# A change to a kernel

A Trainium2 kernel in raw Bass. Each change is traced through the code before it is run; then its result is given, and at the end why.

## The inputs

The reference program's inputs, by name, type and shape:

~~~text
L0_attn_x: float32 [4, 1024, 256]
L0_attn_Wq: float32 [1024, 256]
L0_attn_Wk: float32 [1024, 256]
L0_attn_Wv: float32 [1024, 256]
L0_attn_Wout: float32 [256, 1024]
L0_attn_betas: float32 [1, 16, 1, 64]
L0_ffn_w_gate: float32 [704, 256]
L0_ffn_w_up: float32 [704, 256]
L0_ffn_w_down: float32 [256, 704]
L0_c: float32 [4, 256]
L0_wmod: float32 [256, 1536]
L1_attn_W_q: float32 [256, 256]
L1_attn_b_q: float32 [256]
L1_attn_W_k: float32 [256, 256]
L1_attn_b_k: float32 [256]
L1_attn_W_v: float32 [256, 256]
L1_attn_b_v: float32 [256]
L1_attn_W_o: float32 [256, 256]
L1_attn_b_o: float32 [256]
L1_ffn_w_gate: float32 [704, 256]
L1_ffn_w_up: float32 [704, 256]
L1_ffn_w_down: float32 [256, 704]
L1_c: float32 [4, 256]
L1_wmod: float32 [256, 1536]
~~~

## The kernel

This version passes the check below. Parts that the changes do not touch are left out, as marked.

~~~python
import concourse.bass as bass
from concourse import mybir
from contextlib import ExitStack
import numpy as np
f32 = mybir.dt.float32
bf16 = mybir.dt.bfloat16
i32 = mybir.dt.int32
ALU = mybir.AluOpType
ACT = mybir.ActivationFunctionType
AXX = mybir.AxisListType.X
D = 256
KT = D // 128
NB = 4
T = 1024
NS = T // 128
# ... lines 16 to 22 left out
XB, HB = D // 16, FF // 16
# ... lines 24 to 28 left out
EXACT = float(np.float32((1 / 6 / SIXTH) ** 2))
# ... lines 30 to 32 left out
    def up(self, by=1):
        self.n += by
        return by
class Turns:
    def __init__(self, banks):
        self.banks, self.n, self.freed, self.of = banks, 0, {}, {}
    def take(self, key, sem, value):
        at = self.n % len(self.banks)
        self.n += 1
        self.of[key] = self.banks[at], self.freed.get(at)
        self.freed[at] = (sem, value)
# ... lines 44 to 49 left out
def build(nc, A, out):
    top = ExitStack()
    with top:
        def alloc(ctx, name, shape, dt=f32):
            return ctx.enter_context(nc.sbuf_tensor(name, shape, dt))
        made = {}
        def sem(name):
            if name not in made:
                made[name] = top.enter_context(nc.semaphore(name))
            return made[name]
        g = Shared()
        g.nc, g.A, g.alloc, g.sem, g.top = nc, A, alloc, sem, top
        g.PSUM = top.enter_context(nc.psum_tensor("PSUM", [128, 8, 512], f32))
        g.banks = [g.PSUM[:, n, :] for n in range(8)]
# ... lines 64 to 66 left out
        g.IDENT = alloc(top, "IDENT", [128, 128])
# ... lines 68 to 71 left out
        g.dve, g.dves = Count(), sem("dve_own")
        g.act, g.acts = Count(), sem("act_own")
        g.pool, g.pools = Count(), sem("pool_own")
# ... lines 75 to 84 left out
        second, constants, inputs = top.enter_context(ExitStack()), top.enter_context(ExitStack()), ExitStack()
# ... lines 86 to 120 left out
def load(g, W0):
    A, X = g.A, g.X
    s_x = [g.sem(f"x_in{s}") for s in range(NS)]
    s_id = g.sem("ident_in")
    xs = A["x"].rearrange("(b s p) d -> s p b d", b=NB, p=128)
    with g.nc.Block() as block:
        @block.sync
        def _(sp):
            for s in range(0, NS, 2):
                sp.dma_start(X[:, s * NB:(s + 1) * NB, :], xs[s]).then_inc(s_x[s], 16)
            load_modulation_sync(g, sp, 0)
            for w in "vq":
                sp.dma_start(W0[w][:, :, :], A[f"w{w}0"].rearrange("(t p) n -> p t n", p=128)).then_inc(g.w_in, 16)
        @block.gpsimd
        def _(pool):
            pool.dma_start(g.IDENT[:, :], A["ident"]).then_inc(s_id, 16)
        @block.scalar
        def _(act):
            for s in range(1, NS, 2):
                act.dma_start(X[:, s * NB:(s + 1) * NB, :], xs[s]).then_inc(s_x[s], 16)
            load_modulation_scalar(g, act, 0)
            act.dma_start(W0["k"][:, :, :], A["wk0"].rearrange("(t p) n -> p t n", p=128)).then_inc(g.w_in, 16)
            act.dma_start(W0["o"][:, :, :], A["wo0"].rearrange("(t p) n -> p t n", p=128)).then_inc(g.w_in, 16)
        @block.vector
        def _(dve):
            dve.wait_ge(s_id, 16)
            for s in range(NS):
                dve.wait_ge(s_x[s], 16)
                for b in range(NB):
                    moments(g, dve, s * NB + b).then_inc(g.dves, g.dve.up())
            dve.wait_ge(g.dves, g.dve.n)
# ... lines 152 to 154 left out
        ST = g.alloc(ctx, f"ST{layer}", [128, KT * NB])
# ... lines 156 to 161 left out
        turns = Turns(range(8))
# ... lines 163 to 227 left out
DK = 64
# ... lines 229 to 231 left out
def segment_attention(g, W):
    nc, A, X, MV, RS, IDENT, MODR, MODC = g.nc, g.A, g.X, g.MV, g.RS, g.IDENT, g.MODR, g.MODC
    WO = W["o"]
    with ExitStack() as ctx:
        def alloc(name, shape, dt=f32):
            return g.alloc(ctx, name, shape, dt)
        XN = alloc("XN", [128, 2, D])
        HT = alloc("HT", [128, KT, 2, 128])
        QT = alloc("QT", [128, NH, 128])
        KB = alloc("KB", [128, NH, 2, 128])
# ... lines 242 to 251 left out
        PT = alloc("PT", [128, 2, 4, 128])
# ... lines 253 to 259 left out
        ATTT = SKT[:, :, :].rearrange("p (a c) t -> p a c t", a=2)
        MEM = alloc("MEM", [128, 2, NH, DK + 1])
        NEW = alloc("NEW", [128, NH, DK + 1])
        MP = alloc("MP", [128, NH, 2, DK])
# ... lines 264 to 271 left out
        s_pk, s_tv, s_pq, s_ts, s_qk, s_tr, s_mm, s_xt, s_qs, s_sl, s_dm, s_pv, s_bt, s_am, s_y = (
            g.sem("a_" + n) for n in ("keys", "v_turned", "queries", "sk_turned", "scores", "p_turned", "new_mem", "x_turned", "q_sums",
                                      "selected", "z_spread", "values", "attended", "mem_read", "product"))
# ... lines 275 to 280 left out
        s_vg, s_nr, s_dg, s_mem, s_r, s_selc = (g.sem("a_" + n) for n in ("v_gated", "weights", "z_diag", "mem_added", "x_added", "sel_copied"))
# ... lines 282 to 285 left out
        turns = Turns(range(6))
# ... lines 287 to 289 left out
        for it in range(NIT):
# ... lines 291 to 309 left out
        def bank(kind, it, n):
            return g.banks[turns.of[kind, it, n][0]]
# ... lines 312 to 315 left out
        with nc.Block() as block:
# ... lines 317 to 326 left out
                def take(kind, it, n):
                    at, freed = turns.of[kind, it, n]
                    if freed:
                        pe.wait_ge(*freed)
                    return g.banks[at]
# ... lines 332 to 557 left out
            def _(dve):
                def normalize(it):
                    for half, slot in enumerate(slots(it + 1)):
                        done = dve.tensor_scalar(XN[:, half, :], X[:, slot, :], MV[:, slot, 0:1], RS[:, slot:slot + 1], ALU.subtract, ALU.mult)
                    done.then_inc(s_xn, 1)
# ... lines 563 to 578 left out
                for it in range(NIT):
                    for n in range(4):
                        src = key_view(bank("pk", it, n))
                        cols = slice(n * 32, n * 32 + 32)
# ... lines 583 to 599 left out
                    for step in range(13):
                        if step < 8:
                            view = bank("qk", it, step)[:, :].rearrange("p (n k) -> p n k", k=128)
# ... lines 603 to 621 left out
                        for kind, n in between(it, step):
# ... lines 623 to 648 left out
                            elif kind == "mp":
# ... lines 650 to 652 left out
                                for half in range(2):
                                    sl = slice(64 * half, 64 * half + 64)
                                    done = dve.tensor_tensor(MP[sl, 8 * n:8 * n + 8, half, :], ps[sl, :].rearrange("p (h v) -> p h v", v=DK), MEM[sl, it % 2, 8 * n:8 * n + 8, 0:DK], ALU.mult)
# ... lines 656 to 693 left out
def scale_of(g, dve, src, blocks, small, freed=None):
# ... lines 695 to 697 left out
    dve.tensor_reduce(sc, by_block(src), AXX, ALU.max, apply_absolute_value=True).then_inc(g.dves, g.dve.up())
# ... lines 699 to 709 left out
def feed_forward(g, layer, out=None):
    nc, A, X, MV, RS, IDENT, MODR, PSUM = g.nc, g.A, g.X, g.MV, g.RS, g.IDENT, g.MODR, g.PSUM
    lo, hi = layer * NPAIR, layer * NPAIR + NPAIR
    with ExitStack() as ctx:
        def alloc(name, shape, dt=f32):
            return g.alloc(ctx, f"F{name}{layer}", shape, dt)
        def sem(name):
            return g.sem("f_" + name)
        WGU = [alloc("WG", [128, KT, FF]), alloc("WU", [128, KT, FF])]
        WD = alloc("WD", [128, FT, D])
# ... lines 720 to 723 left out
        XM = alloc("XM", [128, 2, 2, D])
        XN, TX, AX, XQ = (alloc(n, [128, 2 * D]) for n in ("XN", "TX", "AX", "XQ"))
        XQT = alloc("XQT", [128, 2, KT, 2, 128])
        HH, HQ, HQT, SIL, TH, AH = (alloc(n, [128, FT * D]) for n in ("HH", "HQ", "HQT", "SIL", "TH", "AH"))
        SX = alloc("SX", [128, 4 * XB])
        SH = alloc("SH", [128, 4 * HB])
        NMR = alloc("NMR", [128, NT])
        SW = [alloc(f"SW{n}", [128, 2 * FT * XB]) for n in range(3)]
        NAT, WT = [HH, HQ, HQT], [SIL, TH, AH]
# ... lines 733 to 747 left out
        turns = Turns(range(8))
# ... lines 749 to 753 left out
        with nc.Block() as block:
# ... lines 755 to 771 left out
            def _(pe):
# ... lines 773 to 812 left out
                for n in range(3):
                    pe.wait_ge(w_q, layer * 3 + n + 1)
                    row = D if n < 2 else FF
                    for c in range(3):
                        at, freed = turns.of[n, c]
# ... lines 818 to 835 left out
            def _(act):
                def normalize(P):
                    if P >= lo + 2:
                        act.wait_ge(s_mod, P - 1)
                    for e in range(2):
                        t = 2 * (P - lo) + e
                        done = act.activation(XM[:, P % 2, e, :], X[:, t, :], ACT.Identity, bias=NMR[:, t:t + 1], scale=RS[:, t:t + 1])
                    done.then_inc(s_xn, 1)
# ... lines 844 to 872 left out
                def copy_weight(n):
                    for c in range(3):
                        ps = g.banks[turns.of[n, c][0]]
                        act.wait_ge(w_x, layer * 9 + n * 3 + c + 1)
                        for a in range(2):
                            if n < 2:
                                t = 2 * c + a
                                width = min(128, FF - t * 128)
                                done = act.activation(WGU[n][:, :, t * 128:t * 128 + width], ps[:, a * 256:(a + 1) * 256].rearrange("p (k c) -> p k c", k=KT)[:, :, 0:width], ACT.Copy, scale=EXACT)
                            else:
                                k = 2 * c + a
                                rows = min(128, FF - k * 128)
                                done = act.activation(WD[0:rows, k, :], ps[0:rows, a * 256:(a + 1) * 256], ACT.Copy, scale=EXACT)
# ... lines 886 to 920 left out
            def _(dve):
# ... lines 922 to 959 left out
                def scale_weight(n):
                    src = NAT[n][:, 0:blocks[n] * 16]
# ... lines 962 to 964 left out
                def round_weight(n):
                    dve.wait_ge(w_t, layer * 3 + n + 1)
                    src = NAT[n][:, 0:blocks[n] * 16]
# ... lines 968 to 1012 left out
            def _(pool):
# ... lines 1014 to 1018 left out
                def quantize_h(P):
# ... lines 1020 to 1022 left out
                    for e in range(2):
                        done = pool.tensor_tensor(by_block(HQ[:, e * FT * 128:e * FT * 128 + FF]), by_block(AH[:, e * FF:(e + 1) * FF]), spread(SH[:, e * HB:(e + 1) * HB], HB), ALU.mult)
                    done.then_inc(s_hq, 1)
                quantize_x(lo)
                for n in range(3):
                    nb = blocks[n]
                    pool.wait_ge(w_s, layer * 3 + n + 1)
                    pool.tensor_tensor(by_block(NAT[n][:, 0:nb * 16]), by_block(NAT[n][:, 0:nb * 16]), spread(SW[n][:, 0:nb], nb), ALU.mult).then_inc(w_q, 1)
# ... lines 1031 to 1035 left out
DH = D // NH
G = 4
NG = NH // G
GROUPS = NB * NG
QCH = 512
CAUSAL_SCALE = DH ** -0.5
PIECES = [(j, w, mt) for j in range(2) for w in "qk" for mt in range(2)]
# ... lines 1043 to 1050 left out
def load_causal_scalar(g, e):
    e.dma_start(g.C1["WV1"][:, :, :], g.A["wv1"].rearrange("(t p) n -> p t n", p=128)).then_inc(g.w_in, 16)
    e.dma_start(g.C1["BV"][:, :], g.A["bv1"].rearrange("(o d) -> o d", o=1).to_broadcast([128, D])).then_inc(g.w_in, 16)
    e.dma_start(g.C1["SIN"][:, :], g.A["sin"]).then_inc(g.w_in, 16)
def causal_attention(g, constants):
    VA = g.VAO[:, 1:NB + 1, :].rearrange("p b (s h v) -> p b s h v", s=NS, h=NH)
    AO = g.VAO[:, 0:NB, 0:NS * D].rearrange("p b (g s n) -> p b g s n", g=NG, s=NS)
    parts = {w: g.nc.dram_tensor(f"{w}_parts", [NB * D, 3, T], bf16, kind="Internal").ap() for w in "qk"}
    causal_projections(g, VA, parts)
    constants.close()
    causal_core(g, VA, AO, parts)
    causal_output(g, AO)
def causal_projections(g, VA, parts):
    nc, X, MV, RS = g.nc, g.X, g.MV, g.RS
    WQK, WV, BQK, BV, COS, SIN = (g.C1[n] for n in ("WQK", "WV1", "BQK", "BV", "COS", "SIN"))
    with ExitStack() as tmp:
        XN = g.alloc(tmp, "XN1", [128, 4, D])
        HT = [g.alloc(tmp, f"HT1{n}", [128, KT, QCH]) for n in range(2)]
        TA, TB, RO, RE = (g.alloc(tmp, f"T{n}1", [128, 2, QCH]) for n in "ABRE")
        PARTS = g.alloc(tmp, "PARTS", [128, 2, 3, QCH], bf16)
        s_p, s_xt, s_pv = (g.sem("b_" + n) for n in ("projected", "x_turned", "values"))
        s_t, s_re, s_lo, s_xn, s_v, s_one = (g.sem("b_" + n) for n in ("turned", "rest", "low", "x_normed", "v_ready", "ones"))
        s_ro, s_hi, s_mi, s_ht = (g.sem("b_" + n) for n in ("rotated", "high", "mid", "h_ready"))
        s_st = [g.sem(f"b_stored{n}") for n in range(2)]
        turns = Turns(range(8))
# ... lines 1076 to 1087 left out
        def bank(*key):
            return g.banks[turns.of[key][0]]
        with nc.Block() as block:
            @block.sync
            def _(sp):
                for n in range(4 * 2 * NB):
                    j, w, mt = PIECES[n % 8]
                    row = (n // 8) * D + mt * 128
                    sp.wait_ge(s_lo, n + 1)
                    sp.dma_start(parts[w][row:row + 128, :, j * QCH:(j + 1) * QCH], PARTS[:, n % 2, :, :]).then_inc(s_st[n % 2], 16)
                for n in range(2):
                    sp.wait_ge(s_st[n], 16 * 4 * NB)
            @block.tensor
            def _(pe):
                def take(*key):
                    at, freed = turns.of[key]
                    if freed:
                        pe.wait_ge(*freed)
                    return g.banks[at]
                def turn_x(hs):
                    pe.wait_ge(s_xn, hs + 1)
                    for k in range(KT):
                        ps = take("ht", hs, k)
                        for q in range(4):
                            mm = pe.transpose(ps[:, q * 128:(q + 1) * 128], XN[:, q, k * 128:(k + 1) * 128], g.IDENT[:, :])
# ... lines 1113 to 1115 left out
                for n in range(4 * 2 * NB):
                    hs = n // 4
                    j, w, mt = PIECES[n % 8]
                    if n % 4 == 0:
                        pe.wait_ge(s_ht, hs * 2 + 2)
                    for ab in range(2):
                        ps = take("p", n, ab)
                        c0 = (2 * "qk".index(w) + ab) * D + mt * 128
                        for k in range(KT):
                            mm = pe.matmul(ps[:, :], WQK[:, k, c0:c0 + 128], HT[j][:, k, :], start=(k == 0), stop=(k == KT - 1))
# ... lines 1126 to 1128 left out
                    if n % 4 == 3:
                        for q in range(4):
# ... lines 1131 to 1134 left out
                            if q % 2:
                                mm.then_inc(s_pv, 1)
            @block.scalar
            def _(act):
                def columns(hs):
                    b, j = hs // 2, hs % 2
                    for k in range(KT):
                        act.wait_ge(s_xt, hs * 2 + k + 1)
                        if hs >= 2 and k == 0:
                            act.wait_ge(s_pv, (hs - 1) * 2)
                        act.activation(HT[j][:, k, :], bank("ht", hs, k)[:, :], ACT.Identity, bias=g.MODC[:, 0, k, b:b + 1], scale=g.MODC[:, 1, k, b:b + 1]).then_inc(s_ht, 1)
                def middle(n):
                    act.wait_ge(s_re, n + 1)
                    act.activation(PARTS[:, n % 2, 1, :], RE_[:, n % 2, :], ACT.Copy).then_inc(s_mi, 1)
                RE_ = RE
                columns(0)
                for n in range(4 * 2 * NB):
# ... lines 1152 to 1157 left out
                    act.activation(PARTS[:, n % 2, 0, :], RO[:, n % 2, :], ACT.Copy).then_inc(s_hi, 1)
# ... lines 1159 to 1163 left out
            def _(dve):
                def normalize(hs):
                    if hs:
                        dve.wait_ge(s_xt, hs * 2)
                    b, j = hs // 2, hs % 2
                    for q in range(4):
                        slot = (4 * j + q) * NB + b
                        done = dve.tensor_scalar(XN[:, q, :], X[:, slot, :], MV[:, slot, 0:1], RS[:, slot:slot + 1], ALU.subtract, ALU.mult)
                    done.then_inc(s_xn, 1)
                def rest(n):
                    dve.wait_ge(s_hi, n + 1)
                    dve.tensor_tensor(RE[:, n % 2, :], RO[:, n % 2, :], PARTS[:, n % 2, 0, :], ALU.subtract).then_inc(s_re, 1)
                def low(n):
                    dve.wait_ge(s_mi, n + 1)
                    dve.tensor_tensor(PARTS[:, n % 2, 2, :], RE[:, n % 2, :], PARTS[:, n % 2, 1, :], ALU.subtract).then_inc(s_lo, 1)
                normalize(0)
                dve.memset(g.VAO[:, :, :], 1.0).then_inc(s_one, 1)
                dve.wait_ge(g.w_in, 96)
                dve.wait_ge(s_one, 1)
                for n in range(4 * 2 * NB):
                    hs = n // 4
                    j, w, mt = PIECES[n % 8]
                    for ab in range(2):
                        to, tab, col = (TA, TB)[ab], (COS, SIN)[ab], (2 * "qk".index(w) + ab) * 2 + mt
                        dve.wait_ge(s_p, n * 2 + ab + 1)
                        if n >= 2:
                            dve.wait_ge(s_ro, n - 1)
                        dve.scalar_tensor_tensor(to[:, n % 2, :], bank("p", n, ab)[:, :], BQK[:, col:col + 1], tab[:, j * QCH:(j + 1) * QCH], ALU.add, ALU.mult).then_inc(s_t, 1)
                        if n % 4:
                            (rest, low)[ab](n - 1)
                    if n % 4 == 1 and hs + 1 < 2 * NB:
                        normalize(hs + 1)
                    if n % 4 == 3:
                        rest(n)
                        low(n)
                        for q in range(4):
                            dve.wait_ge(s_pv, hs * 2 + q // 2 + 1)
                            done = dve.tensor_tensor(VA[:, n // 8, 4 * j + q, :, 0:DH], bank("v", hs, q // 2)[:, (q % 2) * D:(q % 2 + 1) * D].rearrange("p (h v) -> p h v", v=DH),
                                                     BV[:, :].rearrange("p (h v) -> p h v", v=DH), ALU.add)
                            if q % 2:
                                done.then_inc(s_v, 1)
            @block.gpsimd
            def _(pool):
                for n in range(4 * 2 * NB):
                    pool.wait_ge(s_t, n * 2 + 2)
                    if n >= 2:
# ... lines 1210 to 1287 stand in the diff
                def load(gr):
                    for w in "qk":
                        for at, part in enumerate(PART_ROWS[w]):
                            row = (gr // NG) * D + (gr % NG) * G * DH
# ... lines 1292 to 1463 stand in the diff
        WO = g.alloc(ctx, "WO1", [128, KT, D])
        BO = g.alloc(ctx, "BO1", [128, D])
        AC = g.alloc(ctx, "AC", [128, 2, D])
        AT = g.alloc(ctx, "AT", [128, 2, D])
        YB = g.alloc(ctx, "YB", [128, 2, D])
        s_w, s_at, s_wo = (g.sem("o_" + n) for n in ("weights_in", "turned", "product"))
        s_ac, s_ae, s_yb, s_yg, s_rx = (g.sem("o_" + n) for n in ("att_copied", "att_turned", "biased", "gated", "x_added"))
        turns = Turns(range(8))
        for t in range(NT):
            turns.take(("at", t), s_ae, t + 1)
            turns.take(("wo", t), s_yb, t + 1)
        with nc.Block() as block:
            @block.sync
            def _(sp):
                sp.dma_start(WO[:, :, :], A["wo1"].rearrange("(t p) n -> p t n", p=128)).then_inc(s_w, 16)
            @block.scalar
            def _(act):
                act.dma_start(BO[:, :], A["bo1"].rearrange("(o d) -> o d", o=1).to_broadcast([128, D])).then_inc(s_w, 16)
                for t in range(NT):
                    c = t % 2
                    if t >= 2:
                        act.wait_ge(s_at, t - 1)
                    act.activation(AC[:, c, :].rearrange("p (g n) -> p g n", g=NG), AO[:, t % NB, :, t // NB, :], ACT.Copy).then_inc(s_ac, 1)
                    act.wait_ge(s_at, t + 1)
                    if t >= 2:
                        act.wait_ge(s_wo, t - 1)
                    act.activation(AT[:, c, :], g.banks[turns.of["at", t][0]][:, 0:D], ACT.Copy).then_inc(s_ae, 1)
            @block.tensor
            def _(pe):
                pe.wait_ge(s_w, 32)
                for t in range(NT):
                    c = t % 2
                    at, freed = turns.of["at", t]
                    if freed:
                        pe.wait_ge(*freed)
                    pe.wait_ge(s_ac, t + 1)
                    for k in range(KT):
                        mm = pe.transpose(g.banks[at][:, k * 128:(k + 1) * 128], AC[:, c, k * 128:(k + 1) * 128], g.IDENT[:, :])
                    mm.then_inc(s_at, 1)
                    at, freed = turns.of["wo", t]
                    if freed:
                        pe.wait_ge(*freed)
                    pe.wait_ge(s_ae, t + 1)
                    for k in range(KT):
                        mm = pe.matmul(g.banks[at][:, 0:D], AT[:, c, k * 128:(k + 1) * 128], WO[:, k, :], start=(k == 0), stop=(k == KT - 1))
                    mm.then_inc(s_wo, 1)
            @block.vector
            def _(dve):
                dve.wait_ge(s_w, 32)
                for t in range(NT):
# ... lines 1514 to 1517 left out
                    dve.tensor_tensor(YB[:, c, :], g.banks[turns.of["wo", t][0]][:, 0:D], BO[:, :], ALU.add).then_inc(s_yb, 1)
                    if t:
                        dve.wait_ge(s_rx, t)
                        moments(g, dve, t - 1).then_inc(g.dves, g.dve.up())
                dve.wait_ge(s_rx, NT)
                moments(g, dve, NT - 1).then_inc(g.dves, g.dve.up())
                dve.wait_ge(g.dves, g.dve.n)
            @block.gpsimd
            def _(pool):
                for t in range(NT):
                    c = t % 2
                    pool.wait_ge(s_yb, t + 1)
                    pool.tensor_tensor(YB[:, c, :], YB[:, c, :], MODR[:, t % NB, 0, :], ALU.mult).then_inc(s_yg, 1)
                    pool.wait_ge(s_yg, t + 1)
                    pool.tensor_tensor(X[:, t, :], X[:, t, :], YB[:, c, :], ALU.add).then_inc(s_rx, 1)
def lay_out(inputs):
# ... lines 1534 to 1540 left out
    for l in range(2):
        a[f"wg{l}"], a[f"wu{l}"], a[f"wd{l}"] = (c(g[f"L{l}_ffn_w_{n}"]) for n in ("gate", "up", "down"))
# ... lines 1543 to 1546 left out
    quad, part, hl, half = (n.reshape(-1) for n in np.indices((4, 4, 4, 2)))
    col = np.arange(128) // 64
    a["sel"] = c(((part[:, None, None] < 3) & ((4 * quad + hl)[:, None, None] == np.arange(NH)[None, :, None])
                  & (half[:, None, None] == col[None, None, :])).reshape(128, -1).astype(np.float32))
    a["qsums"] = c(((hl[None, None, :32] == np.arange(4)[None, :, None]) & (half[None, None, :32] == col[:, None, None])).reshape(128, -1).astype(np.float32))
    a["keep"] = c(-np.stack([part >= 1, part >= 2], axis=1).astype(np.float32))
# ... lines 1553 to 1567 left out
def kernel(**inputs):
# ... lines 1569 to 1572 left out
    A = {n: nc.dram_tensor(f"in_{n}", a.shape, mybir.dt.from_np(a.dtype), kind="ExternalInput").ap() for n, a in arrays.items()}
# ... lines 1574 to 1577 left out
~~~

## The check

Each version is built for the chip and then run in the instruction-level simulator with its race detector on. The run must end, and the outputs must be finite and agree with the reference within bounds. A version can fail by a data race, a semaphore race, a deadlock, NaN or inf, wrong values, a read of memory that it has not written, or a refusal by the build. The simulator fills memory that was never written with NaN and refuses most reads of bytes that still belong to an earlier tile.

## Change 1, to the kernel above

~~~diff
--- before.py
+++ after.py
@@ -1210,78 +1210,86 @@
                         pool.wait_ge(s_re, n - 1)
                     pool.tensor_tensor(RO[:, n % 2, :], TA[:, n % 2, :], TB[:, n % 2, :], ALU.add).then_inc(s_ro, 1)
 def max_units():
-    units = [(0, [0, 1, 2, 3], 0, 128, 0), (1, [0, 1], 0, 256, 0), (1, [2, 3], 0, 256, 0)]
-    units += [(t, [h], 0, (t + 1) * 128, 0) for t in (2, 3) for h in range(G)]
-    for t in range(4, NS):
-        for h in range(G):
-            units += [(t, [h], 0, 512, 0), (t, [h], 512, (t - 3) * 128, 1)]
-    return units
+    units = [(0, [0, 1, 2, 3]), (1, [0, 1, 2, 3])]
+    units += [(t, [h, h + 1]) for t in (2, 3) for h in (0, 2)]
+    return units + [(t, [h]) for t in range(4, NS) for h in range(G)]
 UNITS = max_units()
+NU = len(UNITS)
 STEPS = [(j, kt) for j in range(2) for kt in range(4 * j + 4)]
 NST = len(STEPS)
+LEAD = 1.3
 def width_of(j, kt):
     return min(QCH, QCH * (j + 1) - kt * 128)
-def filling():
-    plan, at, cols, done = {}, 0, 0, 0
-    total = sum(len(u[1]) * u[3] for u in UNITS)
-    every = sum(width_of(j, kt) for j, kt in STEPS)
-    for n in range(NST + 1):
-        for place, part in ((0, 1), (1, 1.15), (2, 1.3)):
-            if (place < 2 and n == NST) or (place == 2 and n == 0):
-                continue
-            if place == 1:
-                done += width_of(*STEPS[n])
-            plan[n, place] = []
-            while at < len(UNITS) and cols < total * done * part / every:
-                plan[n, place].append(at)
-                cols += len(UNITS[at][1]) * UNITS[at][3]
-                at += 1
-    assert at == len(UNITS)
+def places(t, heads):
+    if t >= 4:
+        return [(0, 0, heads[0], 0, QCH), (1, 0, heads[0], QCH, (t - 3) * 128)]
+    width = (t + 1) * 128
+    each = 4 if t == 0 else 2 if t == 1 else 1
+    return [(a // each, a % each * width, h, 0, width) for a, h in enumerate(heads)]
+def max_plan():
+    stream = [(gr, u) for gr in range(GROUPS) for u in range(NU)]
+    for gr in range(GROUPS):
+        at = stream.index((gr, NU - 1)) + 3
+        stream.insert(at, (gr, None))
+    cost = {u: len(UNITS[u][1]) * (UNITS[u][0] + 1) * 128 for u in range(NU)}
+    cost[None] = 0
+    whole = sum(cost.values())
+    every = G * sum(width_of(j, kt) for j, kt in STEPS)
+    plan, at, cols = {}, 0, 0
+    for gr in range(-1, GROUPS):
+        for n, (j, kt) in enumerate(STEPS):
+            for h in range(G):
+                if gr < 0 and (n, h) != (NST - 1, G - 1):
+                    continue
+                done = gr + 1 if gr < 0 else gr + (sum(G * width_of(*s) for s in STEPS[:n]) + (h + 1) * width_of(j, kt)) / every
+                plan[gr, n, h] = []
+                while at < len(stream) and cols < whole * (done + LEAD):
+                    plan[gr, n, h].append(stream[at])
+                    cols += cost[stream[at][1]]
+                    at += 1
+    assert at == len(stream)
     return plan
 def causal_core(g, VA, AO, parts):
     nc, A, IDENT, PSUM = g.nc, g.A, g.IDENT, g.PSUM
-    NU = len(UNITS)
-    plan = filling()
+    plan = max_plan()
     rows = nc.dram_tensor("max_rows", [2, G * T], bf16, kind="Internal").ap()
     with ExitStack() as tmp:
         def alloc(name, shape, dt=f32):
             return g.alloc(tmp, name, shape, dt)
         ST = {w: [alloc(f"{w}S{n}", [128, G, T], bf16) for n in range(4)] for w in "qk"}
         VB = [alloc(f"VB{n}", [128, NS, G, 32]) for n in range(2)]
-        PT = [[alloc(f"PT{p}{n}", [128, 2, QCH]) for n in range(2)] for p in range(2)]
+        PT = [alloc(f"PT{n}", [128, G, QCH]) for n in range(2)]
         IDB = alloc("IDB", [128, 128], bf16)
         MU, ML = (alloc(f"M{n}", [128, 128], bf16) for n in "UL")
         MXP = alloc("MXP", [128, 2, G, NS])
         NM = alloc("NM1", [32, 2, 128], bf16)
         OS = alloc("OS", [128, QCH])
         RD = alloc("RD", [128, 4, G])
-        main_banks, o_bank = [g.banks[0:2], g.banks[2:4]], g.banks[7]
+        SB, o_bank = g.banks[0:3], g.banks[3]
         s_mask = g.sem("c_mask_in")
         s_ld = [g.sem(f"c_parts_in{n}") for n in range(4)]
         s_nw, s_nr = g.sem("c_rows_out"), g.sem("c_rows_in")
         s_ms, s_mt, s_s, s_pv, s_ot = (g.sem("c_" + n) for n in ("max_scores", "max_turned", "scores", "attended", "out_turned"))
-        s_c, s_mx, s_mc, s_nh, s_nl, s_vb, s_oa = (g.sem("c_" + n) for n in ("constants", "maxima", "max_joined", "row_high", "row_low", "v_ready", "out_ready"))
-        s_e, s_os, s_o = (g.sem("c_" + n) for n in ("exp", "out_copied", "ones"))
-        turns = Turns(range(4, 7))
-        for gr in range(-1, GROUPS):
-            for n in range(NST + 1):
-                for place in range(3):
-                    if gr >= 0 and place == 2 and n and STEPS[n - 1][1] == 4 * STEPS[n - 1][0] + 3:
-                        mine = [("ot", gr, STEPS[n - 1][0])]
-                    else:
-                        mine = []
-                    units = plan.get((n, place), [])
-                    if gr + 1 < GROUPS:
-                        for u in units:
-                            turns.take(("mx", gr + 1, u), s_mx, (gr + 1) * NU + u + 1)
-                            if u == NU - 1:
-                                turns.take(("mt", gr + 1), s_nl, gr + 2)
-                    for key in mine:
-                        turns.take(key, s_oa, gr * 2 + key[2] + 1)
-        def bank(*key):
-            return g.banks[turns.of[key][0]]
-        def diagonal(u):
-            return UNITS[u][4] == (1 if UNITS[u][0] >= 4 else 0)
+        s_c, s_mx, s_nh, s_nl, s_oa = (g.sem("c_" + n) for n in ("constants", "maxima", "row_high", "row_low", "out_ready"))
+        s_e, s_os, s_o, s_vb = (g.sem("c_" + n) for n in ("exp", "out_copied", "ones", "v_ready"))
+        def closes(at):
+            if at < 0 or STEPS[at % NST][1] != 4 * STEPS[at % NST][0] + 3:
+                return None
+            return at // NST * 2 + STEPS[at % NST][0]
+        turns = Turns(range(2))
+        for key in [(-1, NST - 1, G - 1)] + [(gr, n, h) for gr in range(GROUPS) for n in range(NST) for h in range(G)]:
+            for gr, u in plan[key]:
+                if u is None:
+                    turns.take(("mt", gr), s_nl, gr + 1)
+                else:
+                    turns.take(("mx", gr, u), s_mx, gr * NU + u + 1)
+            at = key[0] * NST + key[1]
+            if key[2] == G - 1 and closes(at - 2) is not None:
+                turns.take(("ot", closes(at - 2)), s_oa, closes(at - 2) + 1)
+        turns.take(("ot", 2 * GROUPS - 1), s_oa, 2 * GROUPS)
+        def pair(*key):
+            at = turns.of[key][0]
+            return PSUM[:, 4 + 2 * at:6 + 2 * at, :]
         with nc.Block() as block:
             @block.sync
             def _(sp):
@@ -1292,172 +1300,173 @@
                             sp.dma_start(ST[w][gr % 4][16 * at:16 * at + 16, :, :], parts[w][row:row + G * DH, part:part + 1, :].rearrange("(h r) a t -> r (h a) t", h=G)).then_inc(s_ld[gr % 4], 16)
                 def max_rows(gr):
                     sp.wait_ge(s_nl, gr + 1)
+                    if gr:
+                        sp.wait_ge(s_nr, 16 * gr)
                     sp.dma_start(rows.rearrange("a (r q) -> r a q", q=128), NM[:, :, :]).then_inc(s_nw, 16)
                     sp.wait_ge(s_nw, 16 * (gr + 1))
                     sp.dma_start(ST["q"][gr % 4][96:98, :, :].rearrange("p h q -> p (h q)"), rows).then_inc(s_nr, 16)
-                load(0)
-                load(1)
+                for gr in range(3):
+                    load(gr)
                 max_rows(0)
                 for gr in range(GROUPS):
-                    if gr + 2 < GROUPS:
-                        if gr >= 2:
-                            sp.wait_ge(s_s, (gr - 1) * NST * 2)
-                        load(gr + 2)
+                    if gr + 3 < GROUPS:
+                        if gr:
+                            sp.wait_ge(s_s, gr * NST * G)
+                        load(gr + 3)
                     if gr + 1 < GROUPS:
-                        if gr == 0:
-                            sp.wait_ge(s_nr, 16)
                         max_rows(gr + 1)
             @block.tensor
             def _(pe):
                 def take(*key):
-                    at, freed = turns.of[key]
+                    freed = turns.of[key][1]
                     if freed:
                         pe.wait_ge(*freed)
-                    return g.banks[at]
-                def max_scores(gr, n, place):
-                    for u in plan.get((n, place), []):
-                        t, heads, k0, width, part = UNITS[u]
+                    return pair(*key)
+                def max_scores(key):
+                    for gr, u in plan[key]:
+                        if u is None:
+                            ps = take("mt", gr)
+                            pe.wait_ge(s_mx, (gr + 1) * NU)
+                            pe.transpose(ps[0:32, 0, 0:128], MXP[:, gr % 2, :, :].rearrange("p h t -> p (h t)"), IDENT[:, :]).then_inc(s_mt, 1)
+                            continue
+                        t, heads = UNITS[u]
                         ps = take("mx", gr, u)
                         if u == 0:
                             pe.wait_ge(s_ld[gr % 4], 192 * (gr // 4 + 1))
-                        for a, h in enumerate(heads):
-                            mm = pe.matmul(ps[:, a * width:(a + 1) * width], ST["q"][gr % 4][0:96, h, t * 128:(t + 1) * 128], ST["k"][gr % 4][0:96, h, k0:k0 + width], start=True, stop=True)
-                            if diagonal(u):
-                                mm = pe.matmul(ps[:, (a + 1) * width - 128:(a + 1) * width], IDB[:, :], MU[:, :], start=False, stop=True, skip_group_check=True)
+                        for b, c0, h, k0, width in places(t, heads):
+                            mm = pe.matmul(ps[:, b, c0:c0 + width], ST["q"][gr % 4][0:96, h, t * 128:(t + 1) * 128], ST["k"][gr % 4][0:96, h, k0:k0 + width], start=True, stop=True)
+                            if k0 + width == (t + 1) * 128:
+                                mm = pe.matmul(ps[:, b, c0 + width - 128:c0 + width], IDB[:, :], MU[:, :], start=False, stop=True, skip_group_check=True)
                         mm.then_inc(s_ms, 1)
-                        if u == NU - 1:
-                            ps = take("mt", gr)
-                            pe.wait_ge(s_mc, gr + 1)
-                            pe.transpose(ps[0:32, 0:128], MXP[:, 0, :, :].rearrange("p h t -> p (h t)"), IDENT[:, :]).then_inc(s_mt, 1)
+                def attend(at):
+                    gr, (j, kt) = at // NST, STEPS[at % NST]
+                    N = width_of(j, kt)
+                    off = max(kt * 128, QCH * j) - QCH * j
+                    pe.wait_ge(s_e, at * G + G)
+                    if at % NST == 0:
+                        pe.wait_ge(s_vb, gr + 1)
+                    if kt == 0 and gr * 2 + j:
+                        pe.wait_ge(s_os, gr * 2 + j)
+                    for h in range(G):
+                        mm = pe.matmul(o_bank[32 * h:32 * h + 32, off:off + N], VB[gr % 2][:, kt, h, :], PT[at % 2][:, h, 0:N],
+                                       start=(kt == 0), stop=(kt == 4 * j + 3), skip_group_check=True)
+                    mm.then_inc(s_pv, 1)
+                def turn_out(c):
+                    ps = take("ot", c)
+                    pe.wait_ge(s_os, c + 1)
+                    for q in range(4):
+                        mm = pe.transpose(ps[:, 0, q * 128:(q + 1) * 128], OS[:, q * 128:(q + 1) * 128], IDENT[:, :])
+                    mm.then_inc(s_ot, 1)
                 pe.wait_ge(s_c, 1)
                 pe.wait_ge(s_o, 3)
-                for n in range(NST + 1):
-                    for place in range(3):
-                        max_scores(0, n, place)
+                max_scores((-1, NST - 1, G - 1))
                 for gr in range(GROUPS):
                     pe.wait_ge(s_nr, 16 * (gr + 1))
-                    for n in range(NST + 1):
-                        if n < NST:
-                            j, kt = STEPS[n]
-                            qs, N = max(kt * 128, QCH * j), width_of(j, kt)
-                            at = gr * NST + n
-                            for pr in range(2):
-                                if at:
-                                    pe.wait_ge(s_e, at * 2 + pr - 1)
-                                for a in range(2):
-                                    h, ps = 2 * pr + a, main_banks[pr][a]
-                                    mm = pe.matmul(ps[:, 0:N], ST["k"][gr % 4][0:98, h, kt * 128:(kt + 1) * 128], ST["q"][gr % 4][0:98, h, qs:qs + N], start=True, stop=True)
-                                    if kt >= 4 * j:
-                                        mm = pe.matmul(ps[:, 0:128], IDB[:, :], ML[:, :], start=False, stop=True, skip_group_check=True)
-                                mm.then_inc(s_s, 1)
-                                if gr + 1 < GROUPS and pr == 0:
-                                    max_scores(gr + 1, n, 0)
-                            if gr + 1 < GROUPS:
-                                max_scores(gr + 1, n, 1)
-                        if n:
-                            m = n - 1
-                            pj, pk = STEPS[m]
-                            qs, N = max(pk * 128, QCH * pj), width_of(pj, pk)
-                            off = qs - QCH * pj
-                            pe.wait_ge(s_e, (gr * NST + m) * 2 + 2)
-                            if m == 0:
-                                pe.wait_ge(s_vb, gr + 1)
-                            if pk == 0 and gr * 2 + pj:
-                                pe.wait_ge(s_os, gr * 2 + pj)
-                            for h in range(G):
-                                mm = pe.matmul(o_bank[32 * h:32 * h + 32, off:off + N], VB[gr % 2][:, pk, h, :], PT[h // 2][m % 2][:, h % 2, 0:N],
-                                               start=(pk == 0), stop=(pk == 4 * pj + 3), skip_group_check=True)
-                            mm.then_inc(s_pv, 1)
-                            if gr + 1 < GROUPS:
-                                max_scores(gr + 1, n, 2)
-                            if pk == 4 * pj + 3:
-                                ps = take("ot", gr, pj)
-                                pe.wait_ge(s_os, gr * 2 + pj + 1)
-                                for q in range(4):
-                                    mm = pe.transpose(ps[:, q * 128:(q + 1) * 128], OS[:, q * 128:(q + 1) * 128], IDENT[:, :])
-                                mm.then_inc(s_ot, 1)
+                    for n in range(NST):
+                        j, kt = STEPS[n]
+                        at, qs, N = gr * NST + n, max(kt * 128, QCH * j), width_of(j, kt)
+                        for h in range(G):
+                            u = at * G + h
+                            ps = SB[u % 3]
+                            if u >= 3:
+                                pe.wait_ge(s_e, u - 2)
+                            mm = pe.matmul(ps[:, 0:N], ST["k"][gr % 4][0:98, h, kt * 128:(kt + 1) * 128], ST["q"][gr % 4][0:98, h, qs:qs + N], start=True, stop=True)
+                            if kt >= 4 * j:
+                                mm = pe.matmul(ps[:, 0:128], IDB[:, :], ML[:, :], start=False, stop=True, skip_group_check=True)
+                            mm.then_inc(s_s, 1)
+                            max_scores((gr, n, h))
+                        if at:
+                            attend(at - 1)
+                        if closes(at - 2) is not None:
+                            turn_out(closes(at - 2))
+                attend(GROUPS * NST - 1)
+                turn_out(2 * GROUPS - 1)
             @block.scalar
             def _(act):
+                def copy_out(c):
+                    act.wait_ge(s_pv, (c // 2) * NST + (4, NST)[c % 2])
+                    if c:
+                        act.wait_ge(s_ot, c)
+                    act.activation(OS[:, :], o_bank[:, :], ACT.Copy).then_inc(s_os, 1)
                 for n, m in enumerate(("mask", "maskT")):
                     act.dma_start(OS[:, n * 128:(n + 1) * 128], A[m]).then_inc(s_mask, 16)
                 act.wait_ge(s_c, 1)
-                for gr in range(GROUPS):
-                    for n in range(NST + 1):
-                        if n < NST:
-                            N = width_of(*STEPS[n])
-                            at = gr * NST + n
-                            for pr in range(2):
-                                act.wait_ge(s_s, at * 2 + pr + 1)
-                                if at >= 2:
-                                    act.wait_ge(s_pv, at - 1)
-                                act.activation(PT[pr][n % 2][:, :, 0:N], PSUM[:, 2 * pr:2 * pr + 2, 0:N], ACT.Exp, scale=CAUSAL_SCALE).then_inc(s_e, 1)
-                        if n and STEPS[n - 1][1] == 4 * STEPS[n - 1][0] + 3:
-                            pj = STEPS[n - 1][0]
-                            act.wait_ge(s_pv, gr * NST + n)
-                            if gr * 2 + pj:
-                                act.wait_ge(s_ot, gr * 2 + pj)
-                            act.activation(OS[:, :], o_bank[:, :], ACT.Copy).then_inc(s_os, 1)
+                for at in range(GROUPS * NST):
+                    N = width_of(*STEPS[at % NST])
+                    for h in range(G):
+                        u = at * G + h
+                        act.wait_ge(s_s, u + 1)
+                        if at >= 2 and h == 0:
+                            act.wait_ge(s_pv, at - 1)
+                        act.activation(PT[at % 2][:, h, 0:N], SB[u % 3][:, 0:N], ACT.Exp, scale=CAUSAL_SCALE).then_inc(s_e, 1)
+                    if closes(at - 1) is not None:
+                        copy_out(closes(at - 1))
+                copy_out(2 * GROUPS - 1)
             @block.vector
             def _(dve):
-                def copy_v(gr):
-                    if gr >= 2:
-                        dve.wait_ge(s_pv, NST * (gr - 1))
-                    dve.tensor_copy(VB[gr % 2][:, :, :, 0:DH + 1], VA[:, gr // NG, :, (gr % NG) * G:(gr % NG + 1) * G, :]).then_inc(s_vb, 1)
-                def maxima(gr, n, place):
-                    for u in plan.get((n, place), []):
-                        t, heads, k0, width, part = UNITS[u]
-                        if u == 0 and gr:
-                            dve.wait_ge(s_mt, gr)
-                        dve.wait_ge(s_ms, gr * NU + u + 1)
-                        dve.tensor_reduce(MXP[:, part, heads[0]:heads[-1] + 1, t], bank("mx", gr, u)[:, 0:width * len(heads)].rearrange("p (a k) -> p a k", k=width),
-                                          AXX, ALU.max, negate=True).then_inc(s_mx, 1)
-                        if u == NU - 1:
-                            dve.wait_ge(s_mx, (gr + 1) * NU)
-                            dve.tensor_tensor(MXP[:, 0, :, 4:NS], MXP[:, 0, :, 4:NS], MXP[:, 1, :, 4:NS], ALU.min).then_inc(s_mc, 1)
-                            ps = bank("mt", gr)
+                def maxima(key):
+                    for gr, u in plan[key]:
+                        if u is None:
+                            ps = pair("mt", gr)
                             dve.wait_ge(s_mt, gr + 1)
                             if gr:
-                                dve.wait_ge(s_nr, 16 * gr)
-                            dve.tensor_copy(NM[:, 0, :], ps[0:32, 0:128]).then_inc(s_nh, 1)
+                                dve.wait_ge(s_nw, 16 * gr)
+                            dve.tensor_copy(NM[:, 0, :], ps[0:32, 0, 0:128]).then_inc(s_nh, 1)
                             dve.wait_ge(s_nh, gr + 1)
-                            dve.tensor_tensor(NM[:, 1, :], ps[0:32, 0:128], NM[:, 0, :], ALU.subtract).then_inc(s_nl, 1)
+                            dve.tensor_tensor(NM[:, 1, :], ps[0:32, 0, 0:128], NM[:, 0, :], ALU.subtract).then_inc(s_nl, 1)
+                            continue
+                        t, heads = UNITS[u]
+                        ps = pair("mx", gr, u)
+                        if t == 0:
+                            src = ps[:, 0, :].rearrange("p (a k) -> p a k", k=128)
+                        elif t == 1:
+                            src = ps.rearrange("p b (a k) -> p (b a) k", k=256)
+                        elif t < 4:
+                            src = ps[:, :, 0:(t + 1) * 128]
+                        else:
+                            src = ps.rearrange("p (o b) k -> p o (b k)", o=1)[:, :, 0:(t + 1) * 128]
+                        if u == 0 and gr >= 2:
+                            dve.wait_ge(s_mt, gr - 1)
+                        dve.wait_ge(s_ms, gr * NU + u + 1)
+                        dve.tensor_reduce(MXP[:, gr % 2, heads[0]:heads[-1] + 1, t], src, AXX, ALU.max, negate=True).then_inc(s_mx, 1)
+                def normalize(c):
+                    gr, j = c // 2, c % 2
+                    view = pair("ot", c)[:, 0, :].rearrange("p (q h v) -> p q h v", q=4, h=G)
+                    dve.wait_ge(s_ot, c + 1)
+                    if c:
+                        dve.wait_ge(s_oa, c)
+                    dve.reciprocal(RD[:, :, :], view[:, :, :, DH]).then_inc(g.dves, g.dve.up())
+                    dve.wait_ge(g.dves, g.dve.n)
+                    dve.tensor_tensor(AO[:, gr // NG, gr % NG, 4 * j:4 * j + 4, :].rearrange("p q (h v) -> p q h v", v=DH), view[:, :, :, 0:DH],
+                                      RD[:, :, :].unsqueeze(3).to_broadcast([128, 4, G, DH]), ALU.mult).then_inc(s_oa, 1)
                 dve.wait_ge(s_mask, 32)
                 dve.tensor_copy(IDB[:, :], IDENT[:, :])
                 for n, m in enumerate((MU, ML)):
                     dve.tensor_copy(m[:, :], OS[:, n * 128:(n + 1) * 128])
-                dve.memset(ST["k"][0][96:98, :, :], 1.0)
-                for n in range(2):
-                    done = dve.memset(VB[n][:, :, :, :], 0.0)
-                done.then_inc(s_c, 1)
-                dve.wait_ge(s_c, 1)
-                copy_v(0)
-                for n in range(NST + 1):
-                    for place in range(3):
-                        maxima(0, n, place)
+                dve.memset(ST["k"][0][96:98, :, :], 1.0).then_inc(s_c, 1)
+                maxima((-1, NST - 1, G - 1))
                 for gr in range(GROUPS):
-                    for n in range(NST + 1):
-                        if gr + 1 < GROUPS:
-                            if n < NST:
-                                maxima(gr + 1, n, 0)
-                                maxima(gr + 1, n, 1)
-                            if n == 5:
-                                copy_v(gr + 1)
-                            if n:
-                                maxima(gr + 1, n, 2)
-                        if n and STEPS[n - 1][1] == 4 * STEPS[n - 1][0] + 3:
-                            pj = STEPS[n - 1][0]
-                            view = bank("ot", gr, pj)[:, :].rearrange("p (q h v) -> p q h v", q=4, h=G)
-                            dve.wait_ge(s_ot, gr * 2 + pj + 1)
-                            if gr * 2 + pj:
-                                dve.wait_ge(s_oa, gr * 2 + pj)
-                            dve.reciprocal(RD[:, :, :], view[:, :, :, DH]).then_inc(g.dves, g.dve.up())
-                            dve.wait_ge(g.dves, g.dve.n)
-                            dve.tensor_tensor(AO[:, gr // NG, gr % NG, 4 * pj:4 * pj + 4, :].rearrange("p q (h v) -> p q h v", v=DH), view[:, :, :, 0:DH],
-                                              RD[:, :, :].unsqueeze(3).to_broadcast([128, 4, G, DH]), ALU.mult).then_inc(s_oa, 1)
+                    for n in range(NST):
+                        for h in range(G):
+                            maxima((gr, n, h))
+                        c = closes(gr * NST + n - 2)
+                        if c is not None:
+                            normalize(c)
+                normalize(2 * GROUPS - 1)
             @block.gpsimd
             def _(pool):
+                def copy_v(gr):
+                    if gr >= 2:
+                        pool.wait_ge(s_pv, NST * (gr - 1))
+                    pool.tensor_copy(VB[gr % 2][:, :, :, 0:DH + 1], VA[:, gr // NG, :, (gr % NG) * G:(gr % NG + 1) * G, :]).then_inc(s_vb, 1)
                 for n in range(1, 4):
                     pool.memset(ST["k"][n][96:98, :, :], 1.0).then_inc(s_o, 1)
+                pool.wait_ge(s_o, 3)
+                for n in range(2):
+                    pool.memset(VB[n][:, :, :, :], 0.0).then_inc(g.pools, g.pool.up())
+                pool.wait_ge(g.pools, g.pool.n)
+                for gr in range(GROUPS):
+                    copy_v(gr)
 def causal_output(g, AO):
     nc, A, X, MODR = g.nc, g.A, g.X, g.MODR
     with ExitStack() as ctx:
~~~

### Trace

1. The diff, hunk by hunk.
- `max_units`: 10 + 16 units with parts become 2 + 4 + 16 = 22 units, one per head for t >= 4, spanning two banks through `places`.
- `max_plan` replaces `filling`: a global stream over groups, keyed (gr, n, h), with `LEAD = 1.3` and a `None` entry for the turn of maxima.
- Buffers: `PT` becomes two [128, G, 512] tiles; `MXP` is indexed by `gr % 2` instead of by part; VB, NM, OS, RD keep their shapes.
- Banks: scores 0..2, output 3, pairs 4-5 and 6-7 by `Turns(range(2))`.
- sync: `load` runs three ahead; `max_rows` waits `s_nr`.
- tensor: per-head scores, `attend(at-1)`, `turn_out` two steps late.
- scalar: exp per head, `copy_out` a step late.
- vector: one reduce per unit, NM guarded by `s_nw`, `normalize`; `copy_v` moves to gpsimd with the memsets of VB.

2. Space. Old PT: 4 × 2 × 512 × 4 = 16 KiB; new: 2 × 4 × 512 × 4 = 16 KiB. Nothing else grows, so this closes.

3. Plan. Cost: t=0 512, t=1 1024, t=2,3 two units of 2 × 384 = 768 and 2 × 512 = 1024, but `cost` is `len(heads)*(t+1)*128`, hence 1536 + 2048, and t=4..7 4 × (640+768+896+1024) = 13312. Whole = 18432. `every` = 4 × (512+384+256+128 + 4×512+512+384+256+128) = 4 × 4608 = 18432.
At key (-1, 11, 3), done = 0, limit 1.3 × 18432 = 23961. This takes all of group 0 and units of group 1 until cols >= 23961: 5529 more. Units 0..5 of group 1 sum 5120, unit 6 (640) reaches 5760 and stops. So seven units of group 1 are planned before group 0's scores.

4. Where does `None` land? `index((gr, 21)) + 3`: stream after insertion is ..., (gr,21), (gr+1,0), (gr+1,1), (gr,None), (gr+1,2). For the last group the insert index exceeds the length, so it is appended at the end. Group 0's None lies in the initial key. For group gr+1 the cost total reached at None is (gr+2) × 18432 + 1536, and the limit is 18432 × (done + 1.3), so it falls at done ≈ gr + 0.78 of group gr, before group gr ends. The last group's None: cols equals whole × GROUPS; it is appended while `cols < whole*(done+1.3)`, true as done approaches GROUPS - 0.3. GROUPS = NB × NG = 8 if NH = 8 (D=256, G = 4; `DH+1 <= 32` needs DH < 32, so NH >= 16 gives DH=16; MXP 32 columns = G × NS holds either way). `ST` rows `16 * at` agree with DH = 16: NG = 4, GROUPS = 16. The assertion holds.

5. Does the tensor wait on something later in its own order? At group gr start it waits `s_nr >= 16(gr+1)`, needing `s_nl = gr+1`, i.e. None of gr, planned in group gr-1 or the prelude. Fine. None waits `s_mx >= (gr+1)*NU`; the dve handles unit 21 of gr earlier. Loads in the prelude: `load(0..2)` come before `max_rows(0)`. In group gr, units of gr+1 and, after done passes about gr+0.7, units of gr+2 occur; group gr+2's first unit waits `s_ld[(gr+2)%4] >= 192*(..)`. `load(gr+3)` for gr-loop value gr is issued after `s_s >= gr*NST*G` and max_rows(gr). For group gr+2, `load(gr+2)` is at loop value gr-1, waiting `s_s >= (gr-1)*48`, i.e. scores through group gr-2 done, then issued after `max_rows(gr-1)`. All precede group gr's work. No cycle.

6. Is ST reuse safe? Load(gr+3) overwrites slot (gr-1)%4; readers are scores and max scores of group gr-1. `s_s >= gr*48` covers scores through gr-1, and in PE order max matmuls of gr-1 came earlier. Rows 96:98 of q slot: `max_rows(gr+1)` writes slot (gr+1)%4, previously read by scores of gr-3; load for that slot at loop gr-2 waited `s_s >= (gr-2)*48`, which covers gr-3. Closed. PE matmul completion in order is stated by the Trainium skill's TensorE page.

7. `s_ld` increments: 192 per load is 12 DMAs of 16. Two loads on one slot are ordered by waits: load(gr+4) follows scores of gr, which followed the full 192. Closed. `s_nr`, `s_nw`: max_rows(gr) waits `s_nr >= 16*gr` before writing rows, so the DRAM rows' earlier reader has landed, and `s_nw` has one transfer at a time.

8. NM: written by dve after `s_nw >= 16*gr`, meaning transfers 0..gr-1 from NM have landed, so NM's readers are finished. Deadlock check: dve in None of gr+1 waits `s_nw 16(gr+1)`, sync's `max_rows(gr)` waits `s_nl gr+1` and `s_nr 16*gr`, all earlier. In the loop before max_rows(gr), sync at loop gr-1 waits `s_s >= (gr-1)*48`, scores through gr-2. None of gr+1 sits in group gr. Closed.

9. MXP. Units of gr+2 write `MXP[:, gr%2]` over that of gr; `dve.wait_ge(s_mt, gr-1)` with gr the current index, i.e. mt of gr-2 done. Good. Group 1's early units 0,1 use half 1 before None of 0. All 32 entries written? Heads 0..3 for t=0,1; pairs for t=2,3; each for t>=4. Each t=0 write covers `0:4`. Yes. The transpose input slice [128, 32], output [32,128] fp32: `ps[0:32, 0, 0:128]` fits.

10. Reduce shapes. t=0: `ps[:,0,:]` as (4,128): heads 0..3, fine. t=1: places gives bank a//2, column a%2*256; src "(b a) k" yields 4 × 256, matching. The merged `(b a)` has uniform stride as bank stride is 512. t=2,3: `ps[:, :, 0:w]` is 2 heads; each = 1, bank 0 and 1. t>=4: 512 + (t-3)*128 = (t+1)*128, contiguous over two banks. The TRN2 errata page says one instruction may read several PSUM banks. Output `MXP[:, p, h0:h1+1, t]` is [128, n], matching the reduced [128, n].
The diagonal mask: `k0+width == (t+1)*128`: for t<4 yes; for t>=4 first part 512 = (t+1)*128 never since t+1 >= 5; second yes. For t=0 the four heads share one bank with start=True each: the second head's start clears has_written over the bank, but each head's mask matmul follows directly its own start. The accumulate target columns' bits are set, so it adds. Closed.

11. Turns order: the construction takes at key (gr, n, h) all plan entries, then at h = 3 an "ot" for `closes(at-2)`. PE: max_scores per h, attend, then turn_out. DVE: maxima for all h, then normalize. Order agrees. `closes(at-2)`: `at < 0` returns None. Step closes at STEPS index 3 (c even) and 11 (c odd); at % NST for negative at-2 is guarded. The freed value recorded for each pair: mx s_mx gr*NU+u+1, counts in stream order; mx increments come in that order. mt: s_nl gr+1; ot: s_oa c+1. Right.
Prelude key for `at` in Turns: key[0] = -1 gives at = -12+11 = -1, closes(-3) None. Good.

12. Deadlock around ot: `turn_out(c)` waits `s_os c+1`; act's copy_out(c) is issued at step index closes(at-1), after the exps of that step, which need scores of step at; `turn_out` is at step at+1 in PE order, later. copy_out waits `s_pv` (c//2)*12 + 4 or 12; attends through step closing: attend(at-1) at PE step at. Fine. Attend(at) with kt==0 waits `s_os >= gr*2+j`: the first attend of a new chunk, step s = closing+1, is issued at PE step s+1, after the scores of step s+1. Act before copy_out needs exps of step s = closing+1, whose scores are issued at PE step s. Those precede. copy_out then happens before exps of s+1. PE's scores at s+1: u needs `s_e >= u-2`, i.e. exp u-3. u = 4(s+1)+3 requires exp 4(s+1), which follows copy_out(c), which needs `s_pv` of the closing attend, issued at PE step s, and `s_ot >= c`, from turn_out(c-1) far earlier. No cycle.

13. Score banks: u uses SB[u%3], waits s_e >= u-2, meaning exps 0..u-3 done. Correct. PT[at%2] is written by act at step at after `s_pv >= at-1`, i.e. attends through at-2. Attend(at) waits `s_e >= at*4+4`. Correct. N varies, attend reads 0:N of its own step. `o_bank` attend in row-quadrants: `start=(kt==0)` clears per quadrant; kt=0 has N = 512 for both j (j=0: 512). Later kt accumulate with offset. Fine.

14. OS: act's copy waits `s_ot >= c`, the earlier turn. First copy overwrites masks in OS; act waited `s_c 1`, whose increment is now on the last memset of dve, after the mask copies reading OS, in DVE order. Does s_c cover the copies' completion? Previously it sat on the VB memsets after the same copies on the same queue, unchanged in kind; the Trainium skill describes Vector as strict FIFO. A larger gap follows anyway: OS is first rewritten after the first chunk's scores. IDB, MU, ML are read by PE after `s_c`; the last instruction on the in-order queue is the 4096-element memset of partitions 96:98.

15. The memset of `ST["k"][0][96:98]` starts at partition 96, as before. The pool memsets for slots 1..3 precede `s_o 3`. PE waits both.16. The correction to step 4: the last None needs done > GROUPS - 1.3 = 14.7, which is inside group 14 and so before group 15's wait `s_nr >= 256`. Step 4's "GROUPS - 0.3" was an arithmetic slip. The conclusion stands, and now covers the deadlock question for the last group.

17. Does moving `copy_v` to gpsimd break anything on VAO? AO row b is VA row b-1. `normalize` of group 4b writes AO row b only after `s_ot`, hence `s_os`, `s_pv`, and the attend's `s_vb >= 4b+1`; copies of groups through 4b-1 are thus done. VB: `pool.wait_ge(s_pv, NST*(gr-1))` covers attends through gr-2, the last user of that half. The memsets are ordered before the copies by `pool.wait_ge(g.pools, g.pool.n)`; columns 17..31 remain zero, read only through `s_vb`. Operands are SBUF fp32, legal for gpsimd.

18. RD and the pair view: `normalize` waits `s_oa >= c` before rewriting RD and `g.dves` between reciprocal and product. Each vector instruction has one PSUM tensor input. The scores' banks 0..2, output 3 and pairs 4..7 are disjoint, and two engines meet in a bank only through the listed waits.

19. Weighing. No count, bank, shape or order was found wrong. The riskiest new access is the write of `MXP[:, gr % 2]` two groups ahead while a turn may be pending; `dve.wait_ge(s_mt, gr - 1)` closes it. Next is the late `copy_out` against the next chunk's attend, closed by `pe.wait_ge(s_os, gr * 2 + j)`. The forecast is a pass.

Verdict before the run: it passes the check (chance of passing: 85 in 100).

### Result

The version passed the check. It also gave the right result on a Trainium2 chip.

## Why change 1 passed

A near version failed with a data race:

~~~text
RaceCondition: Serialization hazard (Pool instruction with Q7 core 0 writing SBUF partitions 96-111 then Pool instruction with Q7 core 6 writing SBUF partitions 96-111): the earlier instruction is Pool instruction #413 and engine Pool is only synchronized with Pool instructions through #410 when the current instruction issues; two Q7 cores both reading, or both writing, the same 16 SBUF partitions at the same time can corrupt data and hang the Pool engine (seen on trn2 hardware). Make the Pool engine wait for the earlier instruction's completion before it issues the current one.
Earlier instruction:
[cut]
~~~

From that version to this one:

~~~diff
--- before.py
+++ after.py
@@ -1462,4 +1462,5 @@
                 for n in range(1, 4):
                     pool.memset(ST["k"][n][96:98, :, :], 1.0).then_inc(s_o, 1)
+                pool.wait_ge(s_o, 3)
                 for n in range(2):
                     pool.memset(VB[n][:, :, :, :], 0.0).then_inc(g.pools, g.pool.up())
~~~

The easiest place to break is the start of the gpsimd stream. `pool.memset(ST["k"][n][96:98, :, :], 1.0)` starts at partition 96, so Q7 core 0 serves partitions from 96 on. `pool.memset(VB[n][:, :, :, :], 0.0)`, which the change moves to this queue, starts at partition 0, so core 6 serves partitions 96-111. The two write different buffers, but they use the same 16 partitions from different cores. Queue order does not order the cores.

`pool.wait_ge(s_o, 3)` keeps it right: the three memsets of `ST` each increment `s_o` once, so all have completed before the first memset of `VB` issues.

The near version differs by that line alone. Its message names core 0, then core 6, both writing partitions 96-111. The earlier instruction is #413, while Pool is synchronized only through #410. The cut message does not name the operands. Likely the pair is the last memset of `ST` and the first of `VB`.

The rule on two cores at the same partitions comes from the message. The GPSIMD page adds that consecutive Pool instructions are no barrier between cores. The later `pool.wait_ge(g.pools, g.pool.n)` orders the memsets of `VB` before `copy_v`, not the memsets of `ST` before those of `VB`.

The trace in hindsight. The forecast was right, but the riskiest spot went unexamined. Step 15 used `s_o` only for the tensor engine ("PE waits both"). Step 17 closed memset to copy, not `ST` memset to `VB` memset, so `pool.wait_ge(s_o, 3)` was never named.

Step 1 is false: "10 + 16 units with parts"; the old list has 3 + 8 + 32 = 43. Step 4's "GROUPS - 0.3" is false, as step 16 says: 16 - 1.3 = 14.7.

Step 14 leans on "unchanged in kind" and strict FIFO; the run reported no fault there. Steps 5, 8 and 12, on deadlock, rest on printed waits, and the run ended.

To carry over. When a change puts a Pool compute instruction with another start partition behind one already on the queue, map both to Q7 cores from their own starts.
